# A change to a kernel

A Trainium2 kernel in raw Bass. Each change is traced through the code before it is run; then its result is given, and at the end why.

## The inputs

From the reference program:

~~~python
kernel_name = 'mk_prb_d1_jaxref_r8_b80a78'
~~~

The reference program's inputs, by name, type and shape:

~~~text
L0_attn_x: float32 [2, 2048, 128]
L0_attn_W_spin: float32 [128, 128]
L0_attn_b_spin: float32 [128]
L0_attn_W_global: float32 [128, 128]
L0_attn_W_J: float32 [128, 128]
L0_attn_beta: float32 [1]
L0_ffn_Wg: float32 [16, 128]
L0_ffn_bg: float32 [16]
L0_ffn_Wgu: float32 [16, 128, 256]
L0_ffn_bgu: float32 [16, 256]
L0_ffn_Wd: float32 [16, 128, 128]
L0_ffn_bd: float32 [16, 128]
~~~

## The kernel

This version passes the check below. Parts that the changes do not touch are left out, as marked.

~~~python
from contextlib import ExitStack
import concourse.bass as bass
from concourse import mybir
F32 = mybir.dt.float32
F32R = mybir.dt.float32r
BF16 = mybir.dt.bfloat16
U32 = mybir.dt.uint32
I32 = mybir.dt.int32
ALU = mybir.AluOpType
ACT = mybir.ActivationFunctionType
AX = mybir.AxisListType
P = 128
EPS = 1e-5
LIMIT = 7.0
ALPHA = 1.702
def build(nc, x, W_spin, b_spin, W_global, W_J, beta, Wg, bg, Wgu, bgu, Wd, bd, out):
    NB, N, D = x.shape
    NE, _, F2 = Wgu.shape
    F = F2 // 2
    assert D == P and F == P and N == 2048 and NB == 2 and NE == 16
    TB = N // P
    NT = NB * TB
    CB = TB // 4
    NCH = NT // 4
    NSB = NCH
    STEPS = NSB * TB
    NSLOT_TILES = 2 * NT + NE
    NG = NSLOT_TILES // 4
    WC = F2 + D
    AC = D + NE
    SCALE = 1.0 / float(D) ** 0.5
    BIG = 3.0e38
    LAG = 2
    RING = 4
    MOE_AT = 5 * TB
    x_v = x.rearrange("b (p t) d -> b p t d", p=P)
    out_v = out.rearrange("b (p t) d -> b p t d", p=P)
    slots_x = nc.dram_tensor("slots_x", [NSLOT_TILES * P, D], F32, kind="Internal").ap()
    slots_y = nc.dram_tensor("slots_y", [NSLOT_TILES * P, D], F32, kind="Internal").ap()
    slots_x_v = slots_x.rearrange("(s p) d -> p s d", p=P)
    slots_y_v = slots_y.rearrange("(s p) d -> p s d", p=P)
    with ExitStack() as ctx:
        def sb(name, shape, dt=F32):
            return ctx.enter_context(nc.sbuf_tensor(name, shape, dt))
        def over(*groups):
            for group in groups[:-1]:
                with ExitStack() as turn:
                    yield [turn.enter_context(nc.sbuf_tensor(*t)) for t in group]
            yield [sb(*t) for t in groups[-1]]
        def sem(name):
            return ctx.enter_context(nc.semaphore(name))
        xn = sb("xn", [P, NT, D])
# ... lines 53 to 79 left out
        AE = sb("AE", [P, NB, D + 2])
        brow = sb("brow", [1, P])
        wglT, Cg = sb("wglT", [P, P]), sb("Cg", [P, P])
        betac = sb("betac", [P, 1])
        stats = sb("stats", [P, NT, 6])
        mv = sb("mv", [P, NT, 2])
        rstd = sb("rstd", [P, NT])
        shift = sb("shift", [P, NT])
        epsc = sb("epsc", [P, 1])
        xsum = sb("xsum", [P, NB, CB + 1])
        mx4 = sb("mx4", [P, 4, 4])
        rden = sb("rden", [P, 4])
        w_slot = sb("w_slot", [P, NG, 4])
        warm = sb("warm", [P, 1])
        iot = sb("iot", [P, NSLOT_TILES], I32)
# ... lines 95 to 105 left out
        MASK = bufs[6].rearrange("p (e t) -> p e t", e=NE)
# ... lines 107 to 109 left out
        def slot_hl(k):
            return tuple(w[:, k].rearrange("p (a b) -> p a b", a=4) for w in (ph, pl))
        slotT = [slot_hl(0), slot_hl(1)]
        gatedT = [slot_hl(2), slot_hl(3)]
        PS = ctx.enter_context(nc.psum_tensor("PS", [P, 8, 512], F32))
        S = PS[:, 0:3]
        E = PS[:, 3]
        MX = PS[:, 4:6]
        O = PS[:, 6:8]
        T = MX
        ld_x = [sem(f"ld_x{c}") for c in range(NCH)]
        ld_w, ld_g, ld_o = sem("ld_w"), sem("ld_g"), sem("ld_o")
        ld_b, ld_e, ld_e0 = sem("ld_b"), sem("ld_e"), sem("ld_e0")
        consts, route_consts, zeroed = sem("consts"), sem("route_consts"), sem("zeroed")
        dchain = sem("dchain")
        dev_in, dev_out, rstd_ready = sem("dev_in"), sem("dev_out"), sem("rstd_ready")
        xn_ready = [sem("xn_ready0"), sem("xn_ready1")]
        folded, turned_w, w_out = sem("folded"), sem("turned_w"), sem("w_out")
        w_cut, bend_fill, bend_out = sem("w_cut"), sem("bend_fill"), sem("bend_out")
        h_fill, h_out, h_cut = sem("h_fill"), sem("h_out"), sem("h_cut")
        row_h, row_l = [sem("row_h0"), sem("row_h1")], [sem("row_l0"), sem("row_l1")]
        s_fill, s_hi, s_lo = sem("s_fill"), sem("s_hi"), sem("s_lo")
# ... lines 132 to 153 left out
        TURN_AT = {i: 4 + i for i in range(4)}
        SPIN_AT = {2 + h: (1, h) for h in range(8)}
        GLOBAL_AT = {11: 0, 13: 1}
        COUNT_AT = {17: 0, 19: 1}
        def field_at(i):
            k, r = divmod(i - 24, TB)
            return (k, r // 2) if k >= 0 and r in (0, 2) and k != 7 else None
        def query_at(i):
            return i // TB + 2 if i % TB == 12 and i // TB + 2 < NSB else None
# ... lines 163 to 181 left out
        def mx_no(k, q):
            return k * 17 + q
        def maxima_at(j):
            return range(-(-4 * j // 3), -(-4 * (j + 1) // 3)) if j < 12 else ()
        def rows_fill(g):
            return g if isinstance(g, int) and g < 2 else 2 * g - 2
        def gated_fill(g):
            return g + NG if isinstance(g, int) and g >= NG - 2 else 2 * g + 3
        def bc(ap, shape, at):
            return ap.unsqueeze(at).broadcast_to(shape)
        def tiles4(ap):
            return ap.rearrange("p (a b) -> p a b", a=4)
        block = ctx.enter_context(nc.Block())
        @block.sync
        def _(sp):
            with nc.allow_non_contiguous_dma(reason="small vectors"):
                def load_x(c):
                    b, t = c // CB, 4 * (c % CB)
                    sp.dma_start(xn[:, 4 * c:4 * c + 4], x_v[b][:, t:t + 4]).then_inc(ld_x[c], 16)
# ... lines 201 to 217 left out
                sp.dma_start(w_f[:, :, F2:WC], Wd.rearrange("e k n -> k e n")).then_inc(ld_e, 16)
                sp.wait_ge(consts, 10)
                sp.dma_start(
                    slots_x.rearrange("(p r) d -> p (r d)", p=P).rearrange("p (a n) -> p a n", n=4 * D),
# ... lines 222 to 230 left out
                def tokens_in(k):
                    if k >= 2:
                        sp.wait_ge(x_added, k - 1)
                    sp.dma_start(xs[:, k % 2], x_v[k // CB][:, 4 * (k % CB):4 * (k % CB) + 4]).then_inc(ld_x[k], 16)
# ... lines 235 to 244 left out
                def rows_in(g, u):
                    sp.wait_ge(t_fill, rows_fill(g) + 1)
                    sp.dma_start(xy[:, u], slots_x_v[:, bass.ds(4 * g + 8, 4)]).then_inc(xg_in[u], 16)
                def results_out(g, u):
                    sp.wait_ge(y_ready, g - 1)
                    sp.dma_start(slots_y_v[:, bass.ds(4 * g - 8, 4)], xy[:, 2 + u]).then_inc(y_out[u], 16)
# ... lines 251 to 267 left out
                for k in range(NSB):
                    sp.wait_ge(stored[k], 16)
        @block.gpsimd
        def _(pool):
            g = nc.gpsimd
            g.memset(ident[:], 0.0).then_inc(consts, 1)
            g.memset(epsc[:], EPS).then_inc(consts, 1)
            g.memset(bend[:, 0:1], 0.0).then_inc(consts, 1)
            pool.wait_ge(consts, 3)
            g.affine_select(out=ident[:], in_=ident[:], compare_op=ALU.not_equal, fill=1.0, base=0,
                            pattern=[[-1, P]], channel_multiplier=1).then_inc(consts, 1)
            g.memset(tri[:], 1.0).then_inc(consts, 1)
            pool.wait_ge(consts, 5)
            g.affine_select(out=tri[:], in_=tri[:], compare_op=ALU.is_gt, fill=0.0, base=0,
                            pattern=[[1, P]], channel_multiplier=-1).then_inc(consts, 1)
            g.memset(onesb[:], 1.0).then_inc(consts, 1)
            g.memset(onesr[:].bitcast(F32), 1.0).then_inc(consts, 1)
            g.iota(iot[:], [[1, NSLOT_TILES]], base=0, channel_multiplier=0).then_inc(consts, 1)
            g.memset(xs[:, 0], 0.0).then_inc(consts, 1)
            g.memset(nmz[:], 0.0).then_inc(consts, 1)
            g.memset(AE[:, :, D:D + 2], 0.0).then_inc(consts, 1)
            pool.wait_ge(consts, 12)
            g.memset(AE[0:1, :, D:D + 1], 1.0).then_inc(consts, 1)
            g.memset(wbd[:].bitcast(F32), 0.0).then_inc(wbd_clear, 1)
            def rows_hi(c):
                g.tensor_copy(rows[c // CB][:, 0, 4 * (c % CB):4 * (c % CB) + 4], xn[:, 4 * c:4 * c + 4]).then_inc(row_h[c // CB], 1)
            def rows_lo(c):
                b, t = c // CB, 4 * (c % CB)
                g.tensor_tensor(rows[b][:, 1, t:t + 4], xn[:, 4 * c:4 * c + 4], rows[b][:, 0, t:t + 4].bitcast(F32),
                                ALU.subtract).then_inc(row_l[b], 1)
            for c in range(CB):
                pool.wait_ge(xn_ready[0], c + 1)
                rows_hi(c)
                pool.wait_ge(row_h[0], c + 1)
                rows_lo(c)
            pool.wait_ge(ld_e, 32)
            pool.wait_ge(ld_e0, 16)
            for k in range(4):
                q = slice(k * NE // 4, (k + 1) * NE // 4)
                g.tensor_tensor(w_f[:, q, 0:F2], w_f[:, q, 0:F2], wgu0[:, q], ALU.subtract).then_inc(wfold, 1)
            pool.wait_ge(wfold, 4)
            g.memset(MASK, 1.0).then_inc(route_consts, 1)
            g.tensor_scalar(rev, iot[:, 0:NE], -1.0, float(NE), ALU.mult, ALU.add).then_inc(route_consts, 1)
            g.tensor_scalar(j128, iot[:, 0:NT], float(P), None, ALU.mult).then_inc(route_consts, 1)
            pool.wait_ge(route_consts, 1)
            g.memset(MASK[:, :, 0:1], 0.0).then_inc(route_consts, 1)
# ... lines 314 to 320 left out
            for c in range(2):
                pool.wait_ge(route_dve, c + 1)
                g.tensor_tensor(KEY, KEY, bc(rev, full, 1), ALU.mult).then_inc(route_pool, 1)
            pool.wait_ge(route_dve, 3)
            g.tensor_tensor(ohb.rearrange("p (t e) -> p t e", t=NT), OH1, OH2, ALU.add).then_inc(oh_ready, 1)
            INC_E, TOT_E = (w.rearrange("p (e t) -> p e t", e=NE) for w in (bufs[4], bufs[3]))
            pool.wait_ge(route_dve, 4)
            g.tensor_tensor(INC_E, INC_E, TOT_E, ALU.subtract).then_inc(route_pool, 1)
            pool.wait_ge(route_dve, 5)
            pool.wait_ge(route_pool, 3)
            g.tensor_tensor(INC_E, INC_E, bc(small[:, 4], flat, 2), ALU.add).then_inc(route_pool, 1)
            pool.wait_ge(route_dve, 6)
            g.tensor_tensor(KEY, OH1, RANK, ALU.mult).then_inc(route_pool, 1)
            g.tensor_tensor(TOT, OH2, RANK, ALU.mult).then_inc(route_pool, 1)
            pool.wait_ge(zeroed, 16)
            pool.wait_ge(s_hi, s_no["T", NCH - 1] + 1)
            for c in range(2):
# ... lines 338 to 347 left out
                pool.wait_ge(routed, c + 1)
                g.tensor_copy(xn[:, :, 0], w12[:, c]).then_inc(weights_in, 1)
                pool.wait_ge(weights_in, c + 1)
                for t in range(NT):
                    pool.indirect_dma_start(slots_x, bass.IndirectOffsetOnAxis(ap=posu[:, c, t:t + 1], axis=0),
                                            xn[:, t], None).then_inc(scat[c], 16)
            def weights_out(n):
                u = n % 2
                pool.wait_ge(xg_in[u], 16 * (n // 2 + 1))
                g.tensor_copy(w_slot[:, n], xy[:, u, :, 0]).then_inc(w_kept, 1)
                pool.wait_ge(w_kept, n + 1)
                g.memset(xy[:, u, :, 0], 1.0).then_inc(ones_in, 1)
# ... lines 360 to 381 left out
        def _(pe):
            mm, turn = nc.tensor.matmul, nc.tensor.transpose
            def three(o, ah, al, bh, bl, start=True, stop=True):
                mm(o, ah, bh, start=start, stop=False)
                mm(o, ah, bl, start=False, stop=False)
                return mm(o, al, bh, start=False, stop=stop)
            def s_bank(*use):
                n = s_no[use]
                if n >= 3:
                    pe.wait_ge(s_lo, n - 2)
                return S[:, n % 3]
            def e_bank(*use):
                n = e_no[use]
                if n:
                    pe.wait_ge(e_free, n)
                return E
            def mx_bank(k, q):
                n = mx_no(k, q)
                if n >= 2:
                    before, use = divmod(n - 2, 17)
                    if use == 16:
                        pe.wait_ge(cr_done, before + 1)
                    else:
                        pe.wait_ge(mx_free, 16 * before + use + 1)
                return MX[:, n % 2]
            pe.wait_ge(consts, 4)
            pe.wait_ge(folded, 2)
            pe.wait_ge(ld_g, 48)
# ... lines 410 to 414 left out
            def turn_tokens(c):
                o = s_bank("T", c)
                pe.wait_ge(xn_ready[c // CB], c % CB + 1)
                for a in range(4):
                    m = turn(o[:, a * P:(a + 1) * P], xn[:, 4 * c + a], ident[:])
                m.then_inc(s_fill, 1)
            def queries(k):
                o = s_bank("G", k)
                b, c = k // CB, k % CB
                pe.wait_ge(s_lo, s_no["T", k] + 1)
                xh, xl = (xT[b][:, a, 512 * c:512 * c + 512] for a in range(2))
                three(o, Hh[:], Hl[:], xh, xl).then_inc(s_fill, 1)
            def maxima(k, q, a, c):
                o = mx_bank(k, q)
                if q == 0:
                    pe.wait_ge(s_hi, s_no["G", k] + 1)
                mm(o, gq[:, k % 3, 0, a * P:(a + 1) * P], xT[k // CB][:, 0, 512 * c:512 * c + 512],
                   start=True, stop=True).then_inc(mx_fill, 1)
            def shift_row(k):
                o = mx_bank(k, 16)
                pe.wait_ge(nmz_ready, k + 1)
                for a in range(4):
                    m = turn(o[:, a * P:(a + 1) * P], nmz[:, a], ident[:])
                m.then_inc(mx_fill, 1)
            def idle_products(n):
                for _ in range(n):
                    mm(O[:, 1], Hh[:], xT[0][:, 0, 0:512], start=True, stop=True)
            turn_tokens(0)
            turn_tokens(1)
            pe.wait_ge(bend_out, 1)
            pe.wait_ge(w_out, 1)
            mm(O[:, 1, P:2 * P], spinT[:], bend[:], start=True, stop=True)
            mm(O[:, 1, 2 * P:3 * P], spinT[:], wglT[:], start=True, stop=True).then_inc(h_fill, 1)
            turn_tokens(2)
            pe.wait_ge(h_cut, 1)
            queries(0)
            idle_products(4)
            turn_tokens(3)
            idle_products(6)
            def spins_and_logits(b, h):
                o = e_bank("S", b, h)
                pe.wait_ge(s_lo, s_no["T", CB * b + h // 2] + 1)
                for a in range(2):
                    t = 2 * h + a
                    tok = slice(t * P, (t + 1) * P)
                    m = three(o[:, a * AC:(a + 1) * AC], xT[b][:, 0, tok], xT[b][:, 1, tok], RGh[:], RGl[:])
                m.then_inc(e_fill, 1)
            pe.wait_ge(w_cut, 1)
            for c in range(CB):
                pe.wait_ge(s_hi, s_no["T", c] + 1)
                if c == 2:
                    queries(1)
                for a in range(4):
                    maxima(0, 4 * c + a, a, c)
                    if a % 2:
                        spins_and_logits(0, 2 * c + a // 2)
            pe.wait_ge(consts, 13)
            shift_row(0)
            idle_products(4)
            def turn_slots(u, bank, count):
                pe.wait_ge(ones_in, count)
                for a in range(4):
                    m = turn(T[:, bank, a * P:(a + 1) * P], xy[:, u, a], ident[:])
                m.then_inc(t_fill, 1)
            def score(i):
                k, j = divmod(i, TB)
                b = k // CB
                o = s_bank("X", i)
                if MOE_AT <= i < MOE_AT + 2:
                    pe.wait_ge(up_ready, NG if s_no["X", i] % 3 == 2 else NG - 1)
                if j == 0:
                    pe.wait_ge(cr_done, k + 1)
                    if b and k == CB:
                        pe.wait_ge(s_lo, s_no["T", NCH - 1] + 1)
                three(o, xT[b][:, 0, j * P:(j + 1) * P], xT[b][:, 1, j * P:(j + 1) * P],
                      gq[:, k % 3, 0], gq[:, k % 3, 1]).then_inc(s_fill, 1)
# ... lines 491 to 505 left out
            def global_row(b):
                o = e_bank("M", b)
                pe.wait_ge(mean_ready, b + 1)
                mm(o[:, 0:P], mean_bc[:], Cg[:], start=True, stop=True).then_inc(e_fill, 1)
            def count_pairs(k):
                o = e_bank("R", k)
                pe.wait_ge(oh_ready, 1)
                mm(o, (onesb, tri)[k][:], ohb, start=True, stop=True).then_inc(e_fill, 1)
            def fields(k, h):
                o = e_bank("F", k, h)
                b = k // CB
                pe.wait_ge(o_kept, k + 1)
                pe.wait_ge(e_free, e_no["M", b] + 1)
                for a in range(2):
                    w, q = D + 2, slice((2 * h + a) * P, (2 * h + a + 1) * P)
                    m = mm(o[:, a * w:(a + 1) * w], oT[:, q], AE[:, b], start=True, stop=True)
                m.then_inc(e_fill, 1)
            def step(i):
                k, j = divmod(i, TB)
                if not MOE_AT <= i < MOE_AT + 2:
                    score(i)
                if i in TURN_AT:
                    turn_tokens(TURN_AT[i])
                if query_at(i):
                    queries(query_at(i))
                if k + 1 < NSB:
                    for q in maxima_at(j):
                        maxima(k + 1, q, q // 4, q % 4)
                    if j == 13:
                        shift_row(k + 1)
                if i >= LAG and not MOE_AT <= i < MOE_AT + LAG:
                    values(i - LAG)
                if i in (MOE_AT - 2, MOE_AT - 1):
                    if i == MOE_AT - 2:
                        pe.wait_ge(cr_done, MOE_AT // TB + 1)
                    turn_slots(i % 2, i % 2, i % 2 + 1)
                if i in SPIN_AT:
                    spins_and_logits(*SPIN_AT[i])
                if i in GLOBAL_AT:
                    global_row(GLOBAL_AT[i])
                if i in COUNT_AT:
                    count_pairs(COUNT_AT[i])
                if field_at(i):
                    fields(*field_at(i))
# ... lines 550 to 552 left out
            def experts_of(g, table, top):
                _, columns = nc.values_load_multi_w_load_instructions(
                    eid[0:1, table, bass.ds(4 * g, 4)], engines=(mybir.EngineType.PE,), min_val=0, max_val=top,
                    skip_runtime_bounds_check_because="the chip's own list of experts")
                return columns
            def gate_up(u, columns):
                xh, xl = slotT[u]
                for a, e in enumerate(columns):
                    cols = bass.ds(e, F2)
                    m = three(PS[:, 2 * u + a // 2, (a % 2) * F2:(a % 2 + 1) * F2], xh[:, a], xl[:, a], wh2[:, cols], wl2[:, cols])
                m.then_inc(gu_done, 1)
            def turn_gated(g, u, bank):
                pe.wait_ge(ga_ready, g + 1)
                for a in range(4):
                    m = turn(T[:, bank, a * P:(a + 1) * P], gu_sb[:, u, 1, a * P:(a + 1) * P], ident[:])
                m.then_inc(t_fill, 1)
            def down(u, at_w, at_b):
                gh, gl = gatedT[u]
                for a in range(4):
                    cols = bass.ds(at_w[a] + F2, D)
                    o = O[:, u, a * P:(a + 1) * P]
                    mm(o, onesr[:], wbd2[:, bass.ds(at_b[a], D)], start=True, stop=False)
                    m = three(o, gh[:, a], gl[:, a], wh2[:, cols], wl2[:, cols], start=False)
                m.then_inc(y_done, 1)
            TOP_W, TOP_B = (NE - 1) * WC, (NE - 1) * D
            def expert_step(g, u, rows=True, results=True):
                columns = experts_of(g, 0, TOP_W)
                if results:
                    down_w, down_b = experts_of(g - 2, 0, TOP_W), experts_of(g - 2, 1, TOP_B)
                pe.wait_ge(t_lo, rows_fill(g) + 1)
                if rows:
                    turn_slots(1 - u, 0, g + 2)
                gate_up(u, columns)
                turn_gated(g - 1, 1 - u, 1 if rows else 0)
                if results:
                    down(u, down_w, down_b)
# ... lines 589 to 618 left out
                values(i)
            fields(7, 0)
            fields(7, 1)
        @block.scalar
        def _(act):
            A = nc.scalar.activation
            def deviation(c):
                act.wait_ge(dev_in, c + 1)
                A(rstd[:, 4 * c:4 * c + 4], mv[:, 4 * c:4 * c + 4, 1], ACT.Sqrt, bias=epsc[:]).then_inc(dev_out, 1)
            def normalise(c):
                act.wait_ge(rstd_ready, c + 1)
                for t in range(4 * c, 4 * c + 4):
                    ins = A(xn[:, t, 1:D], xn[:, t, 1:D], ACT.Identity, bias=shift[:, t:t + 1], scale=rstd[:, t:t + 1])
                ins.then_inc(xn_ready[c // CB], 1)
            def tokens_hi(c):
                n, b = s_no["T", c], c // CB
                act.wait_ge(s_fill, n + 1)
                A(xT[b][:, 0, 512 * (c % CB):512 * (c % CB) + 512], S[:, n % 3], ACT.Identity,
                  accum_out=xsum[:, b, c % CB:c % CB + 1]).then_inc(s_hi, 1)
            def queries_hi(k):
                n = s_no["G", k]
                act.wait_ge(s_fill, n + 1)
                A(gq[:, k % 3, 0], S[:, n % 3], ACT.Copy).then_inc(s_hi, 1)
            def spins_out(b, h):
                act.wait_ge(e_fill, e_no["S", b, h] + 1)
                t = b * TB + 2 * h
                A(sl[:, t:t + 2], E[:, 0:2 * AC].rearrange("p (a n) -> p a n", a=2), ACT.Copy).then_inc(e_free, 1)
            act.wait_ge(consts, 3)
            A(warm[:], epsc[:], ACT.Sqrt)
            deviation(0)
            normalise(0)
            deviation(1)
            act.wait_ge(turned_w, 1)
            A(wglT[:], O[:, 0, 2 * P:3 * P], ACT.Copy).then_inc(w_out, 1)
            act.wait_ge(bend_fill, 1)
            A(bend[:, 1:P], O[:, 1, 1:P], ACT.Copy, scale=SCALE).then_inc(bend_out, 1)
            normalise(1)
            deviation(2)
            tokens_hi(0)
            normalise(2)
            deviation(3)
            act.wait_ge(h_fill, 1)
            A(Hh[:], O[:, 1, P:2 * P], ACT.Copy)
            A(Cg[:], O[:, 1, 2 * P:3 * P], ACT.Copy).then_inc(h_out, 1)
            tokens_hi(1)
            normalise(3)
            A(brow[:], O[0:1, 0, 0:P], ACT.Copy)
            A(AE[:, 0, 0:D], O[:, 0, 0:D], ACT.Copy)
            A(AE[:, 1, 0:D], O[:, 0, 0:D], ACT.Copy)
            A(RGh[:], O[:, 0, 0:AC], ACT.Copy).then_inc(w_out, 1)
            tokens_hi(2)
            queries_hi(0)
            deviation(4)
            deviation(5)
            tokens_hi(3)
            spins_out(0, 0)
            spins_out(0, 1)
            normalise(4)
            deviation(6)
            deviation(7)
            A(warm[:], epsc[:], ACT.Exp)
            spins_out(0, 2)
            spins_out(0, 3)
            normalise(5)
            queries_hi(1)
            spins_out(0, 4)
            spins_out(0, 5)
            normalise(6)
            spins_out(0, 6)
            spins_out(0, 7)
            def exponent(i):
                n = s_no["X", i]
                act.wait_ge(s_fill, n + 1)
                A(S[:, n % 3], S[:, n % 3], ACT.Exp).then_inc(exp_done, 1)
            def prob_hi(i):
                n = s_no["X", i]
                if i >= RING:
                    act.wait_ge(pv_done, i - RING + 1)
                if MOE_AT <= i < MOE_AT + 2:
                    act.wait_ge(gu_done, NG - 1 + i - MOE_AT)
                act.wait_ge(exp_done, i + 1)
                A(ph[:, i % RING], S[:, n % 3], ACT.Copy).then_inc(s_hi, 1)
            def shift_in(k):
                n = mx_no(k, 16)
                act.wait_ge(mx_fill, n + 1)
                A(gq[0:1, k % 3, 0], MX[0:1, n % 2], ACT.Copy).then_inc(cr_done, 1)
            def values_hi(k):
                if k == 0:
                    act.wait_ge(wbd_in, 32)
                act.wait_ge(pv_done, TB * (k + 1))
                A(oT[:], O[:, k % 2], ACT.Copy).then_inc(o_kept, 1)
            def rows_hi(n, bank, g, u):
                if not (isinstance(g, int) and g < 2):
                    act.wait_ge(gu_done, g - 1)
                act.wait_ge(t_fill, n + 1)
                A(slotT[u][0], tiles4(T[:, bank]), ACT.Copy).then_inc(t_hi, 1)
            def squash(k):
                act.wait_ge(e_free, e_no["F", k, 1] + 1)
                if k == 0:
                    act.wait_ge(ld_o, 16)
                A(field[:, 4 * k:4 * k + 4], field[:, 4 * k:4 * k + 4], ACT.Tanh, scale=betac[:]).then_inc(tanh_ready, 1)
            def step(i):
                k, j = divmod(i, TB)
                if not MOE_AT <= i < MOE_AT + 2:
                    exponent(i)
                    prob_hi(i)
                if i in TURN_AT:
                    tokens_hi(TURN_AT[i])
                if query_at(i):
                    queries_hi(query_at(i))
                if j == 13 and k + 1 < NSB:
                    shift_in(k + 1)
                if i in SPIN_AT:
                    spins_out(*SPIN_AT[i])
                if j == 2 and k and k != 5:
                    values_hi(k - 1)
                if j == 12 and k:
                    squash(k - 1)
                if i in (MOE_AT - 2, MOE_AT - 1):
                    act.wait_ge(pv_done, i - 1)
                    rows_hi(i % 2, i % 2, i % 2, i % 2)
                if i == 14:
                    act.wait_ge(dlt, 1)
                    A(mk[:, 5], mk[:, 4], ACT.Exp).then_inc(exp_dlt, 1)
                if 34 <= i < 38:
                    if i == 34:
                        act.wait_ge(route_done, 1)
                    c = i - 34
                    A(rows[1][:, 0, 4 * c:4 * c + 4, 1:D], xn[:, TB + 4 * c:TB + 4 * c + 4, 1:D], ACT.Copy).then_inc(row_h[1], 1)
            shift_in(0)
            normalise(7)
            for i in range(MOE_AT):
                step(i)
            values_hi(4)
            def gated_hi(n, bank, g, u):
                if not (isinstance(g, int) and g < 2):
                    act.wait_ge(y_done, g - 1)
                act.wait_ge(t_fill, n + 1)
                A(gatedT[u][0], tiles4(T[:, bank]), ACT.Copy).then_inc(t_hi, 1)
            def sigmoid_half(g, u):
                act.wait_ge(gate_ready, g + 1)
                if not (isinstance(g, int) and g == 0):
                    act.wait_ge(ga_ready, g)
                A(th[:], gu_sb[:, u, 0], ACT.Tanh, scale=ALPHA).then_inc(th_ready, 1)
            def y_copy(g, u):
                act.wait_ge(y_done, g + 1)
                if g >= 2:
                    act.wait_ge(y_out[u], 16 * (g // 2))
                for a in range(4):
                    ins = A(xy[:, 2 + u, a], O[:, u, a * P:(a + 1) * P], ACT.Copy, scale=w_slot[:, g, a:a + 1])
                ins.then_inc(y_ready, 1)
            sigmoid_half(0, 0)
            for n in range(1, NG):
# ... lines 772 to 790 left out
        def _(dve):
            v = nc.vector
            count = [0]
            def link(ins):
                count[0] += 1
                ins.then_inc(dchain, 1)
                dve.wait_ge(dchain, count[0])
            def moments(c):
                dve.wait_ge(ld_x[c], 16)
                for t in range(4 * c, 4 * c + 4):
                    ins = v.bn_stats(stats[:, t], xn[:, t])
                link(ins)
                for t in range(4 * c, 4 * c + 4):
                    ins = v.bn_aggr(mv[:, t], stats[:, t])
                ins.then_inc(dev_in, 1)
                v.memset(xn[:, 4 * c:4 * c + 4, 0:1], 1.0)
            def inverse(c):
                dve.wait_ge(dev_out, c + 1)
                r = rstd[:, 4 * c:4 * c + 4]
                link(v.reciprocal(r, r))
                v.scalar_tensor_tensor(out=shift[:, 4 * c:4 * c + 4], in0=mv[:, 4 * c:4 * c + 4, 0], scalar=-1.0, in1=r,
                                       op0=ALU.mult, op1=ALU.mult).then_inc(rstd_ready, 1)
            def lo(use, dst, high):
                n = s_no[use]
                dve.wait_ge(s_hi, n + 1)
                v.tensor_tensor(dst, S[:, n % 3], high.bitcast(F32), ALU.subtract).then_inc(s_lo, 1)
            def tokens_lo(c):
                xh, xl = (xT[c // CB][:, a, 512 * (c % CB):512 * (c % CB) + 512] for a in range(2))
                lo(("T", c), xl, xh)
            def queries_lo(k):
                lo(("G", k), gq[:, k % 3, 1], gq[:, k % 3, 0])
            def prob_lo(i):
                lo(("X", i), pl[:, i % RING], ph[:, i % RING])
            def maximum(k, q, a, c):
                n = mx_no(k, q)
                dve.wait_ge(mx_fill, n + 1)
                v.tensor_reduce(mx4[:, a, c:c + 1], MX[:, n % 2], AX.X, ALU.max).then_inc(mx_free, 1)
            def shifts(k):
                dve.wait_ge(mx_free, 16 * k + 16)
                v.tensor_reduce(nmz[:, :, 0], mx4[:], AX.X, ALU.max, negate=True).then_inc(nmz_ready, 1)
            def mean_step(b):
                dve.wait_ge(s_hi, s_no["T", CB * b + CB - 1] + 1)
                link(v.tensor_reduce(xsum[:, b, CB:CB + 1], xsum[:, b, 0:CB], AX.X, ALU.add))
                link(v.tensor_scalar(xsum[:, b, CB:CB + 1], xsum[:, b, CB:CB + 1], 1.0 / N, None, ALU.mult))
                v.tensor_scalar(mean_bc[:], ident[:], 0.0, xsum[:, b, CB:CB + 1], ALU.mult, ALU.add).then_inc(mean_ready, 1)
            def global_in(b):
                dve.wait_ge(e_fill, e_no["M", b] + 1)
                dve.wait_ge(w_cut, 1)
                v.tensor_tensor(AE[0:1, b, 0:D], E[0:1, 0:P], brow[:], ALU.add).then_inc(e_free, 1)
            def combine(k, h):
                w = D + 2
                dve.wait_ge(e_fill, e_no["F", k, h] + 1)
                parts = E[:, 0:2 * w].rearrange("p (a n) -> p a n", a=2)
                link(v.reciprocal(rden[:, 2 * h:2 * h + 2], parts[:, :, D]))
                for a in range(2):
                    t = 4 * k + 2 * h + a
                    ins = v.scalar_tensor_tensor(out=field[:, t], in0=parts[:, a, 0:D], scalar=rden[:, 2 * h + a:2 * h + a + 1],
                                                 in1=field[:, t], op0=ALU.mult, op1=ALU.add)
                ins.then_inc(e_free, 1)
            moments(0)
            dve.wait_ge(ld_w, 48)
            v.tensor_scalar(spinT[:, 1:P], w3_st[:, 0, 1:P], w3_st[:, 0, 0:1], None, ALU.subtract).then_inc(folded, 1)
            inverse(0)
            dve.wait_ge(ld_g, 48)
            v.tensor_scalar(wg_f[:, 1:P], w3_st[0:NE, 3, 1:P], w3_st[0:NE, 3, 0:1], None, ALU.subtract).then_inc(folded, 1)
            moments(1)
            inverse(1)
            moments(2)
            inverse(2)
            moments(3)
            tokens_lo(0)
            inverse(3)
            dve.wait_ge(h_out, 1)
            v.tensor_tensor(Hl[:], O[:, 1, P:2 * P], Hh[:].bitcast(F32), ALU.subtract).then_inc(h_cut, 1)
            tokens_lo(1)
            moments(4)
            moments(5)
            dve.wait_ge(w_out, 2)
            v.tensor_tensor(RGl[:], O[:, 0, 0:AC], RGh[:].bitcast(F32), ALU.subtract).then_inc(w_cut, 1)
            tokens_lo(2)
            inverse(4)
            inverse(5)
            for a in range(4):
                maximum(0, a, a, 0)
            queries_lo(0)
            tokens_lo(3)
            moments(6)
            moments(7)
            for a in range(4):
                maximum(0, 4 + a, a, 1)
            inverse(6)
            inverse(7)
            for a in range(4):
                maximum(0, 8 + a, a, 2)
            queries_lo(1)
            for a in range(4):
                maximum(0, 12 + a, a, 3)
            dve.wait_ge(consts, 13)
            shifts(0)
            dve.wait_ge(ld_b, 32)
            up_bias = b_st[:, 0:F2].rearrange("p (f s) -> p f s", s=2)[:, :, 1]
            v.tensor_scalar(up_bias, up_bias, 1.0, None, ALU.add).then_inc(b_one, 1)
            by_expert = "p (e t) -> p e t"
            flat = [P, NE, NT]
            TOT_F, INC_F = bufs[3], bufs[4]
            TOT_E, INC_E, KEY_E = (w.rearrange(by_expert, e=NE) for w in (bufs[3], bufs[4], bufs[0]))
            full = [P, NT, NE]
            def route(piece):
# ... lines 899 to 931 left out
                elif piece == 7:
                    link(v.memset(small[:, 2], 1.0))
                    link(v.tensor_tensor_scan(ends[:], small[:, 2], small[:, 1], 0.0, ALU.mult, ALU.add))
                    link(v.tensor_tensor(small[:, 3], ends[:], small[:, 1], ALU.subtract))
                    v.tensor_scalar(small[:, 4], small[:, 3], float(P), None, ALU.mult).then_inc(route_dve, 1)
                elif piece == 8:
                    dve.wait_ge(e_fill, e_no["R", 1] + 1)
                    dve.wait_ge(route_pool, 4)
                    v.tensor_tensor(RANK, E.rearrange("p (t e) -> p t e", t=NT), INC_E.rearrange("p e t -> p t e"),
                                    ALU.add).then_inc(e_free, 1)
                    dve.wait_ge(e_free, e_no["R", 1] + 1)
                    v.tensor_copy(small[:, 0], small[:, 1]).then_inc(route_dve, 1)
# ... lines 944 to 959 left out
            ROUTE_AT = {10: 0, 12: 1, 13: 2, 15: 3, 17: 4, 18: 5, 19: 6, 20: 7, 22: 8, 24: 9, 25: 10, 27: 11, 29: 12}
            def slot_lo(n, bank, pair):
                dve.wait_ge(t_hi, n + 1)
                v.tensor_tensor(pair[1], tiles4(T[:, bank]), pair[0].bitcast(F32), ALU.subtract).then_inc(t_lo, 1)
            def add_x(k):
                dve.wait_ge(ld_x[k], 32)
                dve.wait_ge(tanh_ready, k + 1)
                f = field[:, 4 * k:4 * k + 4]
                v.tensor_tensor(f, f, xs[:, k % 2], ALU.add).then_inc(x_added, 1)
            def add_both(k):
                dve.wait_ge(gat[k], 128)
                v.tensor_tensor(made[:, k % 6], made[:, k % 6], gy[:, k % 2], ALU.add).then_inc(both_added, 1)
            def finish(k):
                dve.wait_ge(both_added, k + 1)
                dve.wait_ge(x_added, k + 1)
                v.tensor_tensor(made[:, k % 6], made[:, k % 6], field[:, 4 * k:4 * k + 4], ALU.add).then_inc(fin_ready, 1)
            ADD_X_AT = {40: 0, 54: 1, 66: 2, 78: 3, 94: 4, 110: 5, 126: 6}
            BOTH_AT = {MOE_AT + 11 + 6 * k: k for k in range(7)}
            FINISH_AT = {MOE_AT + 12 + 6 * k - (k == 6): k for k in range(7)}
            def step(i):
                k, j = divmod(i, TB)
                if i and not MOE_AT <= i < MOE_AT + 3:
                    prob_lo(i - 1)
                    if i == MOE_AT - 1:
                        slot_lo(0, 0, slotT[0])
                    if i - 1 in TURN_AT:
                        tokens_lo(TURN_AT[i - 1])
                    if query_at(i - 1):
                        queries_lo(query_at(i - 1))
                if k + 1 < NSB:
                    for q in maxima_at(j):
                        maximum(k + 1, q, q // 4, q % 4)
                    if j == 12:
                        shifts(k + 1)
                if field_at(i):
                    combine(*field_at(i))
                if i == 10:
                    mean_step(0)
                if i == 11:
                    global_in(0)
                if i == 12:
                    mean_step(1)
                if i == 13:
                    global_in(1)
                if i in ROUTE_AT:
                    route(ROUTE_AT[i])
                if i in ADD_X_AT:
                    add_x(ADD_X_AT[i])
                if i in BOTH_AT:
                    add_both(BOTH_AT[i])
                if i in FINISH_AT:
                    finish(FINISH_AT[i])
# ... lines 1012 to 1018 left out
            def gate_up(g, u):
                dve.wait_ge(gu_done, g + 1)
                t3 = PS[:, 2 * u:2 * u + 2].rearrange("p b (a f s) -> p (b a) f s", a=2, s=2)
                gate, up = (gu_sb[:, u, s].rearrange("p (a f) -> p a f", a=4) for s in range(2))
                v.tensor_scalar(gate, t3[:, :, :, 0], LIMIT, 0.5, ALU.min, ALU.mult).then_inc(gate_ready, 1)
                v.tensor_scalar(up, t3[:, :, :, 1], 1.0 - LIMIT, 1.0 + LIMIT, ALU.max, ALU.min).then_inc(up_ready, 1)
            def gated(g, u):
                dve.wait_ge(th_ready, g + 1)
                dve.wait_ge(au_ready, g + 1)
                v.scalar_tensor_tensor(out=gu_sb[:, u, 1], in0=th[:], scalar=1.0, in1=gu_sb[:, u, 1],
                                       op0=ALU.add, op1=ALU.mult).then_inc(ga_ready, 1)
            def expert_step(g, u, rows=True):
                if rows:
                    slot_lo(2 * g, 0, slotT[1 - u])
                gated(g - 1, 1 - u)
                gate_up(g, u)
                slot_lo(2 * g + (1 if rows else 0), 1 if rows else 0, gatedT[1 - u])
            gate_up(0, 0)
            expert_step(1, 1)
            with dve.Fori(1, NG // 2 - 1) as j:
                expert_step(2 * j, 0)
# ... lines 1040 to 1055 left out
            dve.wait_ge(tanh_ready, NSB)
            v.tensor_tensor(made[:, 1], made[:, 1], field[:, NT - 4:NT], ALU.add).then_inc(fin_ready, 1)
_INS = ["L0_attn_x", "L0_attn_W_spin", "L0_attn_b_spin", "L0_attn_W_global", "L0_attn_W_J", "L0_attn_beta",
        "L0_ffn_Wg", "L0_ffn_bg", "L0_ffn_Wgu", "L0_ffn_bgu", "L0_ffn_Wd", "L0_ffn_bd"]
def kernel(**inputs):
# ... lines 1061 to 1066 left out
    for name in _INS:
        a = _np.ascontiguousarray(inputs[name])
        arrays[f"in_{name}"] = a
        args.append(nc.dram_tensor(f"in_{name}", a.shape, _mybir.dt.from_np(a.dtype), kind="ExternalInput").ap())
    shape = inputs["L0_attn_x"].shape
    args.append(nc.dram_tensor("out_y", shape, _mybir.dt.float32, kind="ExternalOutput").ap())
# ... lines 1073 to 1076 left out
~~~

## The check

Each version is built for the chip and then run in the instruction-level simulator with its race detector on. The run must end, and the outputs must be finite and agree with the reference within bounds. A version can fail by a data race, a semaphore race, a deadlock, NaN or inf, wrong values, a read of memory that it has not written, or a refusal by the build. The simulator fills memory that was never written with NaN and refuses most reads of bytes that still belong to an earlier tile.

## Change 1, to the kernel above

~~~diff
--- before.py
+++ after.py
@@ -85,7 +85,7 @@
         mv = sb("mv", [P, NT, 2])
         rstd = sb("rstd", [P, NT])
         shift = sb("shift", [P, NT])
-        epsc = sb("epsc", [P, 1])
+        nhalf = sb("nhalf", [P, 4])
         xsum = sb("xsum", [P, NB, CB + 1])
         mx4 = sb("mx4", [P, 4, 4])
         rden = sb("rden", [P, 4])
@@ -122,7 +122,7 @@
         ld_b, ld_e, ld_e0 = sem("ld_b"), sem("ld_e"), sem("ld_e0")
         consts, route_consts, zeroed = sem("consts"), sem("route_consts"), sem("zeroed")
         dchain = sem("dchain")
-        dev_in, dev_out, rstd_ready = sem("dev_in"), sem("dev_out"), sem("rstd_ready")
+        dev_in, rstd_ready, var_up, root = sem("dev_in"), sem("rstd_ready"), sem("var_up"), sem("root")
         xn_ready = [sem("xn_ready0"), sem("xn_ready1")]
         folded, turned_w, w_out = sem("folded"), sem("turned_w"), sem("w_out")
         w_cut, bend_fill, bend_out = sem("w_cut"), sem("bend_fill"), sem("bend_out")
@@ -271,7 +271,7 @@
         def _(pool):
             g = nc.gpsimd
             g.memset(ident[:], 0.0).then_inc(consts, 1)
-            g.memset(epsc[:], EPS).then_inc(consts, 1)
+            g.memset(nhalf[:], -0.5).then_inc(consts, 1)
             g.memset(bend[:, 0:1], 0.0).then_inc(consts, 1)
             pool.wait_ge(consts, 3)
             g.affine_select(out=ident[:], in_=ident[:], compare_op=ALU.not_equal, fill=1.0, base=0,
@@ -295,11 +295,26 @@
                 b, t = c // CB, 4 * (c % CB)
                 g.tensor_tensor(rows[b][:, 1, t:t + 4], xn[:, 4 * c:4 * c + 4], rows[b][:, 0, t:t + 4].bitcast(F32),
                                 ALU.subtract).then_inc(row_l[b], 1)
-            for c in range(CB):
+            def scales(c):
+                pool.wait_ge(dev_in, c + 1)
+                q = slice(4 * c, 4 * c + 4)
+                g.tensor_scalar(mv[:, q, 1], mv[:, q, 1], EPS, None, ALU.add).then_inc(var_up, 1)
+                g.tensor_scalar(mv[:, q, 0], mv[:, q, 0], -1.0, None, ALU.mult).then_inc(var_up, 1)
+                pool.wait_ge(var_up, 2 * c + 2)
+                g.tensor_tensor(rstd[:, q], mv[:, q, 1], nhalf[:], ALU.pow).then_inc(root, 1)
+                pool.wait_ge(root, c + 1)
+                g.tensor_tensor(shift[:, q], mv[:, q, 0], rstd[:, q], ALU.mult).then_inc(rstd_ready, 1)
+            def rows_of(c):
                 pool.wait_ge(xn_ready[0], c + 1)
                 rows_hi(c)
                 pool.wait_ge(row_h[0], c + 1)
                 rows_lo(c)
+            for c in range(6):
+                scales(c)
+            for c in range(CB):
+                rows_of(c)
+            scales(6)
+            scales(7)
             pool.wait_ge(ld_e, 32)
             pool.wait_ge(ld_e0, 16)
             for k in range(4):
@@ -450,7 +465,7 @@
             queries(0)
             idle_products(4)
             turn_tokens(3)
-            idle_products(6)
+            idle_products(1)
             def spins_and_logits(b, h):
                 o = e_bank("S", b, h)
                 pe.wait_ge(s_lo, s_no["T", CB * b + h // 2] + 1)
@@ -622,14 +637,12 @@
         @block.scalar
         def _(act):
             A = nc.scalar.activation
-            def deviation(c):
-                act.wait_ge(dev_in, c + 1)
-                A(rstd[:, 4 * c:4 * c + 4], mv[:, 4 * c:4 * c + 4, 1], ACT.Sqrt, bias=epsc[:]).then_inc(dev_out, 1)
-            def normalise(c):
+            def normalise(c, first=0, last=4):
                 act.wait_ge(rstd_ready, c + 1)
-                for t in range(4 * c, 4 * c + 4):
+                for t in range(4 * c + first, 4 * c + last):
                     ins = A(xn[:, t, 1:D], xn[:, t, 1:D], ACT.Identity, bias=shift[:, t:t + 1], scale=rstd[:, t:t + 1])
-                ins.then_inc(xn_ready[c // CB], 1)
+                if last == 4:
+                    ins.then_inc(xn_ready[c // CB], 1)
             def tokens_hi(c):
                 n, b = s_no["T", c], c // CB
                 act.wait_ge(s_fill, n + 1)
@@ -644,48 +657,33 @@
                 t = b * TB + 2 * h
                 A(sl[:, t:t + 2], E[:, 0:2 * AC].rearrange("p (a n) -> p a n", a=2), ACT.Copy).then_inc(e_free, 1)
             act.wait_ge(consts, 3)
-            A(warm[:], epsc[:], ACT.Sqrt)
-            deviation(0)
+            A(warm[:], nhalf[:, 0:1], ACT.Exp)
             normalise(0)
-            deviation(1)
             act.wait_ge(turned_w, 1)
             A(wglT[:], O[:, 0, 2 * P:3 * P], ACT.Copy).then_inc(w_out, 1)
             act.wait_ge(bend_fill, 1)
             A(bend[:, 1:P], O[:, 1, 1:P], ACT.Copy, scale=SCALE).then_inc(bend_out, 1)
             normalise(1)
-            deviation(2)
             tokens_hi(0)
             normalise(2)
-            deviation(3)
             act.wait_ge(h_fill, 1)
             A(Hh[:], O[:, 1, P:2 * P], ACT.Copy)
             A(Cg[:], O[:, 1, 2 * P:3 * P], ACT.Copy).then_inc(h_out, 1)
             tokens_hi(1)
             normalise(3)
-            A(brow[:], O[0:1, 0, 0:P], ACT.Copy)
-            A(AE[:, 0, 0:D], O[:, 0, 0:D], ACT.Copy)
-            A(AE[:, 1, 0:D], O[:, 0, 0:D], ACT.Copy)
             A(RGh[:], O[:, 0, 0:AC], ACT.Copy).then_inc(w_out, 1)
             tokens_hi(2)
             queries_hi(0)
-            deviation(4)
-            deviation(5)
+            A(brow[:], O[0:1, 0, 0:P], ACT.Copy)
+            A(AE[:, 0, 0:D], O[:, 0, 0:D], ACT.Copy)
+            A(AE[:, 1, 0:D], O[:, 0, 0:D], ACT.Copy).then_inc(w_out, 1)
             tokens_hi(3)
-            spins_out(0, 0)
-            spins_out(0, 1)
-            normalise(4)
-            deviation(6)
-            deviation(7)
-            A(warm[:], epsc[:], ACT.Exp)
-            spins_out(0, 2)
-            spins_out(0, 3)
-            normalise(5)
+            for h in range(4):
+                spins_out(0, h)
+                normalise(4 + h // 2, h % 2 * 2, h % 2 * 2 + 2)
             queries_hi(1)
-            spins_out(0, 4)
-            spins_out(0, 5)
-            normalise(6)
-            spins_out(0, 6)
-            spins_out(0, 7)
+            for h in range(4, 8):
+                spins_out(0, h)
             def exponent(i):
                 n = s_no["X", i]
                 act.wait_ge(s_fill, n + 1)
@@ -746,9 +744,10 @@
                     c = i - 34
                     A(rows[1][:, 0, 4 * c:4 * c + 4, 1:D], xn[:, TB + 4 * c:TB + 4 * c + 4, 1:D], ACT.Copy).then_inc(row_h[1], 1)
             shift_in(0)
-            normalise(7)
             for i in range(MOE_AT):
                 step(i)
+                if i < 2:
+                    normalise(6 + i)
             values_hi(4)
             def gated_hi(n, bank, g, u):
                 if not (isinstance(g, int) and g < 2):
@@ -800,16 +799,10 @@
                 for t in range(4 * c, 4 * c + 4):
                     ins = v.bn_stats(stats[:, t], xn[:, t])
                 link(ins)
+                v.memset(xn[:, 4 * c:4 * c + 4, 0:1], 1.0)
                 for t in range(4 * c, 4 * c + 4):
                     ins = v.bn_aggr(mv[:, t], stats[:, t])
                 ins.then_inc(dev_in, 1)
-                v.memset(xn[:, 4 * c:4 * c + 4, 0:1], 1.0)
-            def inverse(c):
-                dve.wait_ge(dev_out, c + 1)
-                r = rstd[:, 4 * c:4 * c + 4]
-                link(v.reciprocal(r, r))
-                v.scalar_tensor_tensor(out=shift[:, 4 * c:4 * c + 4], in0=mv[:, 4 * c:4 * c + 4, 0], scalar=-1.0, in1=r,
-                                       op0=ALU.mult, op1=ALU.mult).then_inc(rstd_ready, 1)
             def lo(use, dst, high):
                 n = s_no[use]
                 dve.wait_ge(s_hi, n + 1)
@@ -850,43 +843,31 @@
             moments(0)
             dve.wait_ge(ld_w, 48)
             v.tensor_scalar(spinT[:, 1:P], w3_st[:, 0, 1:P], w3_st[:, 0, 0:1], None, ALU.subtract).then_inc(folded, 1)
-            inverse(0)
             dve.wait_ge(ld_g, 48)
             v.tensor_scalar(wg_f[:, 1:P], w3_st[0:NE, 3, 1:P], w3_st[0:NE, 3, 0:1], None, ALU.subtract).then_inc(folded, 1)
             moments(1)
-            inverse(1)
             moments(2)
-            inverse(2)
             moments(3)
             tokens_lo(0)
-            inverse(3)
             dve.wait_ge(h_out, 1)
             v.tensor_tensor(Hl[:], O[:, 1, P:2 * P], Hh[:].bitcast(F32), ALU.subtract).then_inc(h_cut, 1)
             tokens_lo(1)
             moments(4)
-            moments(5)
             dve.wait_ge(w_out, 2)
             v.tensor_tensor(RGl[:], O[:, 0, 0:AC], RGh[:].bitcast(F32), ALU.subtract).then_inc(w_cut, 1)
             tokens_lo(2)
-            inverse(4)
-            inverse(5)
             for a in range(4):
                 maximum(0, a, a, 0)
             queries_lo(0)
             tokens_lo(3)
+            moments(5)
+            for q in range(4, 16):
+                maximum(0, q, q % 4, q // 4)
+            dve.wait_ge(consts, 13)
+            shifts(0)
+            queries_lo(1)
             moments(6)
             moments(7)
-            for a in range(4):
-                maximum(0, 4 + a, a, 1)
-            inverse(6)
-            inverse(7)
-            for a in range(4):
-                maximum(0, 8 + a, a, 2)
-            queries_lo(1)
-            for a in range(4):
-                maximum(0, 12 + a, a, 3)
-            dve.wait_ge(consts, 13)
-            shifts(0)
             dve.wait_ge(ld_b, 32)
             up_bias = b_st[:, 0:F2].rearrange("p (f s) -> p f s", s=2)[:, :, 1]
             v.tensor_scalar(up_bias, up_bias, 1.0, None, ALU.add).then_inc(b_one, 1)
@@ -1028,9 +1009,9 @@
                 v.scalar_tensor_tensor(out=gu_sb[:, u, 1], in0=th[:], scalar=1.0, in1=gu_sb[:, u, 1],
                                        op0=ALU.add, op1=ALU.mult).then_inc(ga_ready, 1)
             def expert_step(g, u, rows=True):
+                gated(g - 1, 1 - u)
                 if rows:
                     slot_lo(2 * g, 0, slotT[1 - u])
-                gated(g - 1, 1 - u)
                 gate_up(g, u)
                 slot_lo(2 * g + (1 if rows else 0), 1 if rows else 0, gatedT[1 - u])
             gate_up(0, 0)
~~~

### Trace

1. The diff, in order.
 - `epsc` [P,1] becomes `nhalf` [P,4].
 - Semaphore `dev_out` goes; `var_up` and `root` come.
 - Pool: `nhalf` is set to -0.5. `scales(c)` works on `mv`, `rstd`, `shift` for c = 0..5, then `rows_of(0..3)`, then `scales(6)` and `scales(7)`.
 - PE: `idle_products(6)` becomes 1.
 - ACT: `deviation` is gone and `normalise` is split into halves. `brow` and the two `AE` copies move behind `queries_hi(0)`, with a third `w_out` increment. `normalise(6)` and `normalise(7)` follow steps 0 and 1.
 - DVE: the `xn` column memset moves before `bn_aggr`, `inverse` is gone, moments 5..7 come later, maxima 4..15 form one loop, and `queries_lo(1)` comes after `shifts(0)`.
 - DVE `expert_step`: `gated` goes before `slot_lo(2g)`.

2. Arithmetic of `scales`. `mv[:, q, 1]` gets +EPS, `mv[:, q, 0]` is multiplied by -1, then `rstd = (var+eps)^-0.5` and `shift = -mean * rstd`. The old path took the square root, the reciprocal, then mean * -1 * r, so the value is the same. All operands are [P,4] F32 in SBUF, and Pool touches no PSUM. The Trainium skill does not list `pow` for Pool `tensor_tensor`. No printed rule refuses it, so some build risk remains.

3. Ordering inside `scales`. Trip 0 waits dev_in 1, both in-place ops raise `var_up` to 2, the wait is 2, pow raises `root` to 1, the wait is 1, and the multiply raises `rstd_ready` to 1. Trip 4 has dev_in 5, var_up 10, root 5, rstd_ready 5. Trip 7 has 8, 16, 8, 8. Each same-engine read sits behind a semaphore. `nhalf` is covered by `pool.wait_ge(consts, 12)`. `consts` still runs to 13, since one memset replaced one memset. ACT's warm read of `nhalf` follows `act.wait_ge(consts, 3)`, reached only after the three memsets.

4. Column memset in `moments`. Could it overwrite column 0 while `bn_stats` still reads it? `link(ins)` waits for the last `bn_stats` first. Could PE or Pool read the column before it is set? The memset precedes `ins.then_inc(dev_in, 1)` on the in-order DVE queue. The chain dev_in, rstd_ready, xn_ready then reaches every printed reader. The removed `inverse` used to supply this order; the move restores it.

5. ACT and DVE prologue as a cycle hunt. The printed S uses are T0=0, T1=1, T2=2, G0=3, T3=4, G1=5. Normalise 0..3 need dev_in 4, and the DVE gives moments 0..3 before any wait on ACT's `s_hi`. `Hl` needs h_out 1, and queries(0) needs h_cut. Moments(4) comes before the w_out 2 wait. RGh waits only on normalise(3) and earlier items, so w_out 2 arrives, then w_cut 1, and PE enters its maxima loop.

6. Middle trips. ACT runs `spins_out(0,0)`, half of normalise(4) (rstd_ready 5, from moments(4)), `spins_out(0,1)`, the other half, `spins_out(0,2)`, then `normalise(5,0,2)` with rstd_ready 6. That needs moments(5), behind DVE maxima 0..3, `queries_lo(0)` and `tokens_lo(3)`. Maxima 0..3 need PE past `spins(0,0)` only, plus MX releases by the DVE itself. `tokens_lo(3)` needs s_hi 5, already given. Moments(5) therefore runs. PE's `spins(0,4)` needs e_free 4, from `spins_out(0,3)` after half of normalise(5); the DVE issued moments(5) before maximum 4. No cycle.

7. Maxima indices. PE sends `maxima(0, 4*c + a, a, c)` and the DVE takes `maximum(0, q, q % 4, q // 4)`. For q=4 this is a=0, c=1; for q=15, a=3, c=3. They match, and mx_free reaches 16 before `shifts(0)`.

8. Later `queries_lo(1)`. PE X0 (n=6) needs s_lo 4, X0's successor (n=7) needs 5, and only n=8 needs s_lo 6. The DVE gives the sixth after `shifts(0)`, which waits only on maxima. The DVE then does moments(6) and (7) before its steps.

9. Normalise 6 and 7. PE turns chunk 4 at step 0 and 5 at step 1, needing xn_ready[1] of 1 and 2. The `last == 4` halves gave exactly one each. Step 2 needs 3, from normalise(6) after ACT step 0; step 3 needs 4, from normalise(7) after step 1. Pool reaches `scales(6)` after `rows_of(3)`, which needs xn_ready[0] at 4, given by normalise(3). ACT step 0 needs nothing from DVE beyond score(0) and T4, whose S banks are freed by then.

10. Late `brow` and `AE`. `global_in` waits w_cut, which no longer covers them. Does anything else? The DVE earlier ran `tokens_lo(3)`, waiting s_hi 5 from `tokens_hi(3)`, which ACT issues after both `AE` copies on its strict FIFO queue. `brow` and `AE` are complete at step 11. `fields` reads `AE` after e_free of M, hence after the DVE. PE's later writes to O bank 0 need probability 0, which follows `AE` on ACT.

11. Bank 6 in that window. After w_out 2 the DVE reads `O[:, 0, 0:AC]` for `RGl`, while ACT may reach `brow`, reading the same bank. No printed semaphore orders these two reads. Both only read, so no byte changes, but the Trainium skill's PSUM page counts ACT-read against DVE-read on one bank and quadrant as a collision. In time, ACT has two 512-wide copies (`tokens_hi(2)`, `queries_hi(0)`) between `RGh` and `brow`. `RGl` is 144 columns wide and starts at w_out 2 if moments(4) is done. Overlap requires a late DVE. Whether the detector counts two unordered reads is not shown; this stays the chief risk.

12. Third `w_out` increment. Printed waits ask for 1 and 2, with ACT the only printed producer, so 3 harms neither.

13. `expert_step` swap. `gated(g-1)` waits th_ready g and au_ready g, both fed by gate_up(g-1) of the previous DVE step. ACT's loop body is left out, but its `sigmoid_half(0,0)` precedes the loop. PE `turn_gated` writes bank 5 after ga_ready g, and bank 5's last reader `slot_lo(2g-1)` precedes `gated` in DVE order. PE's next `turn_slots` into bank 4 waits t_lo 2g+1, which is `slot_lo(2g)` itself. For g=1, PE waits t_lo 2, both early fills. At the last step, `turn_gated` uses bank 4, whose reader `slot_lo(2*NG-4)` is covered by t_lo 2NG-3. `down` for g-2 needs t_lo 2g, implied by ga_ready g. All hold.

14. Names and remaining waits. No printed line still uses `epsc` or `dev_out`. Growth is 12 bytes per partition. `idle_products` raises no semaphore, so the cut loses no wait.

15. Weighing. Every printed count and order closes. The riskiest new accesses are the late `brow` and `AE` copies: their data use is closed by the s_hi wait in `tokens_lo(3)`, while their bank-6 read beside `RGl` is unordered but read-only. Pool `pow` is a smaller risk. The forecast is a pass, with a bank conflict as the first alternative.

Verdict before the run: it passes the check (chance of passing: 77 in 100).

### Result

The version failed with a data race.

~~~text
PsumBankConflict: PSUM bank conflict (core 0): DVE READ(PS) and the earlier Activation READ(PS) both use PSUM bank 6, partitions 0-31, and nothing orders them: the earlier instruction is Activation instruction #29 and engine DVE is only synchronized with Activation instructions through #24.
Prior Instruction I-3803 : ACT Activation out=[dt.float32@AE_set+130:[[260, 128], [1, 128]]] in=[dt.float32@PS_set+3072:[[4096, 128], [1, 128]], 0, 1, 0] func=ActivationFunctionType.Copy  update:S[w_out]++1
Current Instruction I-4940 : DVE TensorTensor wait:S[w_out]>=2 out=[dt.float32r@RGl_set:[[144, 128], [1, 144]]] in=[dt.float32@PS_set+3072:[[4096, 128], [1, 144]], dt.float32@RGh_set:[[144, 128], [1, 144]]] op=AluOpType.subtract  update:S[w_cut]++1
~~~

## Trying a fix

Step 11 found it: the DVE TensorTensor into `RGl` waits w_out 2, and the later Activation `AE` copy (#29, known only through #24) reads bank 6 too. ACT must wait for `w_cut` before `brow`; this keeps the late copies and covers all three.

~~~diff
--- before.py
+++ after.py
@@ -675,4 +675,5 @@
             tokens_hi(2)
             queries_hi(0)
+            act.wait_ge(w_cut, 1)
             A(brow[:], O[0:1, 0, 0:P], ACT.Copy)
             A(AE[:, 0, 0:D], O[:, 0, 0:D], ACT.Copy)
~~~

The `RGl` subtract raises `w_cut` to 1, so all three late bank-6 reads follow it. The new risk is a cycle, but the DVE reaches `w_cut` through h_out 1, s_hi 2, w_out 2 and moments(4), all fed before the new wait. `queries_hi(0)` also precedes it. Order between `AE` and `global_in` still comes from `tokens_lo(3)`. The values of Pool `pow` and left-out lines remain risks that the first fault may have hidden. Chance of passing: 84 in 100.

The patched version passed the check.

The pass confirms that one wait orders the three late bank-6 reads after the subtraction; the patched version was not run on a chip. It is a real order and cures the fault. It gives up any overlap of those copies, and of `tokens_hi(3)` queued behind them, with DVE work up to `w_cut`. Raising the `RGl` wait to `w_out` 3 would be another place, at the price of a later `w_cut`.

## Why change 1 failed

The rule that decides is that two engines' accesses to one PSUM bank and quadrant need an order even when both read; the message applies it, and the Trainium skill's PSUM page says that such reads raise `PSUM_COLLISION` and can return wrong data. Before the change the three copies preceded `RGh` on the in-order ACT queue, so `w_out` 2 covered them. A chip would be harmed whenever the reads overlap in time; whether they would here was not run.

The trace in hindsight. Step 11 found the missing order and the page's rule, then set both aside. It leaned on two 512-wide copies lying between `RGh` and `brow`, and on doubt whether the detector counts reads against reads. Elapsed time is not an order: ACT waited for nothing from the subtraction. The result reports the unordered reads as a data race.

Step 15 repeated the error, calling the access "unordered but read-only" and forecasting a pass. Step 11's "no byte changes" misses that colliding reads can themselves return wrong values.

Step 10 argued that the copies are complete before their readers, which is a separate question from sharing the bank. Its sentence on PE's later writes to O rests on `values`, which is left out. The smaller risk named in step 2, Pool `pow`, is also in the patched version, so the check accepts it.

To carry over. When a PSUM read moves behind the increment that used to cover it, check it against every other engine's access to that bank and quadrant, reads included, and require a semaphore rather than intervening work.
